# A change to a kernel

A Trainium2 kernel in raw Bass. Each change is traced through the code before it is run; then its result is given, and at the end why.

## The inputs

From the reference program:

~~~python
kernel_name = 'mk_decoder_preln_d2_seqx_r8_7674d2'
~~~

The reference program's inputs, by name, type and shape:

~~~text
x: float32 [16, 64, 256]
ctx_2048: float32 [16, 64, 256]
pos_BxS2: int32 [16, 64]
itok_BxS_4096_4607: int32 [16, 64]
mask_BxS2_ik0: int32 [16, 64]
L0_attn_Wqkv_w: float32 [768, 256]
L0_attn_Wqkv_b: float32 [768]
L0_attn_out_w: float32 [256, 256]
L0_attn_out_b: float32 [256]
L0_xattn_Wq: float32 [256, 256]
L0_xattn_bq: float32 [256]
L0_xattn_Wk: float32 [256, 256]
L0_xattn_bk: float32 [256]
L0_xattn_Wv: float32 [256, 256]
L0_xattn_bv: float32 [256]
L0_xattn_Wo: float32 [256, 256]
L0_xattn_bo: float32 [256]
L0_xattn_ln_gamma: float32 [256]
L0_xattn_ln_beta: float32 [256]
L0_xattn_residual_scale: float32 []
L0_ffn_norm_w: float32 [256]
L0_ffn_gate_w: float32 [32, 256]
L0_ffn_w13: float32 [32, 256, 256]
L0_ffn_w2: float32 [32, 128, 256]
L0_ffn_shared_gate_w: float32 [256, 128]
L0_ffn_shared_up_w: float32 [256, 128]
L0_ffn_shared_down_w: float32 [128, 256]
L1_attn_w_qkv: float32 [768, 256]
L1_attn_w_o: float32 [256, 256]
L1_xattn_Wq: float32 [2048, 256]
L1_xattn_Wk: float32 [512, 256]
L1_xattn_Wv: float32 [512, 256]
L1_xattn_Wo: float32 [256, 2048]
L1_xattn_q_norm_w: float32 [128]
L1_xattn_k_norm_w: float32 [128]
L1_ffn_gate_w: float32 [64, 256]
L1_ffn_gu_w: float32 [64, 128, 256]
L1_ffn_dp_w: float32 [64, 256, 64]
L1_ffn_sh_gate_w: float32 [64, 256]
L1_ffn_sh_up_w: float32 [64, 256]
L1_ffn_sh_down_w: float32 [256, 64]
L1_ffn_sh_gate1_w: float32 [1, 256]
~~~

## The kernel

This version passes the check below. Parts that the changes do not touch are left out, as marked.

~~~python
import numpy as np
import concourse.bass as bass
from concourse import mybir
from contextlib import ExitStack
F32 = mybir.dt.float32
F16 = mybir.dt.float16
I32 = mybir.dt.int32
U32 = mybir.dt.uint32
ALU = mybir.AluOpType
ACT = mybir.ActivationFunctionType
AX = mybir.AxisListType
P = 128
B, S, D = 16, 64, 256
NT = B * S // P
DC = D // P
H = 16
HD = D // H
# ... lines 18 to 22 left out
class Store:
    def __init__(self, nc, last=False):
# ... lines 25 to 27 left out
    def sb(self, name, shape, dt=F32):
        return self.stack.enter_context(self.nc.sbuf_tensor(name, shape, dt))
    def ps(self, name, shape):
        return self.stack.enter_context(self.nc.psum_tensor(name, shape, F32))
    def sem(self, name):
        self.held.append(self.nc.alloc_semaphore(name))
        return self.held[-1]
# ... lines 35 to 38 left out
    def sems(self, prefix, names):
        return [self.sem(f"{prefix}_{n}") for n in names.split()]
def bcast(ap, axis, n):
    shape = list(ap.shape)
    shape.insert(axis, n)
    return ap.unsqueeze(axis).to_broadcast(shape)
def looped(eng, body, tiles=NT):
    with eng.Fori(0, tiles // 2) as i:
        body(i * 2, 0)
        body(i * 2 + 1, 1)
def skewed(eng, early, mixed, late):
    early(0, 0)
    mixed(0, 0, 1, 1)
    with eng.Fori(0, (NT - 4) // 2) as i:
        mixed(i * 2 + 1, 1, i * 2 + 2, 0)
        mixed(i * 2 + 2, 0, i * 2 + 3, 1)
    mixed(NT - 3, 1, NT - 2, 0)
    mixed(NT - 2, 0, NT - 1, 1)
    late(NT - 1, 1)
def there(n, count=NT):
    return type(n) is not int or 0 <= n < count
def attention16(nc, C, tag, kind, w, ahead=None):
    cross, causal, biased = kind == "cross", kind == "causal", kind == "self"
    x, ident, hmask, neghalf = C["x"], C["ident"], C["hmask"], C["neghalf"]
    m = Store(nc)
    with m.stack:
        sb, ps = m.sb, m.ps
        wq, wk, wv, wo, loaded, nload = (w[k] for k in ("wq", "wk", "wv", "wo", "loaded", "count"))
        bq, bk = w.get("bq"), w.get("bk")
        bv, bo, gamma, beta = (w.get(k) for k in ("bv", "bo", "gamma", "beta"))
        st = sb(f"{tag}st", [P, 2, 6])
        mv = sb(f"{tag}mv", [P, 2, 4])
        hn = sb(f"{tag}hn", [P, 2, D])
# ... lines 72 to 103 left out
        def _(pool):
# ... lines 105 to 109 left out
            def root(n, u):
                pool.wait_ge(var_ok, n + 1)
                pool.tensor_tensor(mv[:, u, 3:4], mv[:, u, 2:3], neghalf[:, 0:1], ALU.pow).then_inc(rstd_ok, 1)
# ... lines 113 to 141 left out
        def _(act):
# ... lines 143 to 145 left out
            def q_copy(n, u):
                act.wait_ge(k_out, n + 1)
                for c in range(DC):
                    if causal:
                        ins = act.activation(qT[:, u, c, :], p_qk[:, 0, c, :], ACT.Copy)
                    else:
                        ins = act.activation(qT[:, u, c, :], p_qk[:, 0, c, :], ACT.Identity,
                                             bias=(bk if cross else bq)[:, c:c + 1])
# ... lines 154 to 164 left out
            def early(n, u):
                h_out(0, 0)
                q_copy(0, 0)
                h_out(1, 1)
                exps(0, 0)
            def mixed(n, u, n1, u1):
# ... lines 171 to 183 left out
        def _(pe):
            def turn(n, u):
                pe.wait_ge(hn_ok, n + 1)
                for c in range(DC):
                    ins = pe.transpose(p_tp[:, c, :], hn[:, u, P * c:P * c + P], ident[:, :])
                ins.then_inc(turned, 1)
# ... lines 190 to 248 left out
            def early(n, u):
                turn(0, 0)
                qk(0, 0)
                values(0, 0)
                scores(0, 0)
                turn(1, 1)
            def mixed(n, u, n1, u1):
# ... lines 256 to 279 left out
        def _(dve):
# ... lines 281 to 300 left out
            def v_copy(n, u):
                dve.wait_ge(v_ok, n + 1)
                for b in range(2):
                    for par in range(2):
# ... lines 305 to 308 left out
                        else:
                            bias = bv[S * b:S * b + S, :].rearrange("p (n a d) -> p n a d", a=2, d=HD)[:, :, par, :]
# ... lines 311 to 379 left out
            def early(n, u):
                norm_a(0, 0)
                norm_b(0, 0)
                norm_a(1, 1)
                norm_b(1, 1)
                k_mask(0, 0)
                v_copy(0, 0)
                soft(0, 0)
            def mixed(n, u, n1, u1):
# ... lines 389 to 405 left out
XH, KVH, XD = 16, 4, 128
# ... lines 407 to 416 left out
def rope_tables(nc, C, a):
    m = Store(nc)
    with m.stack:
# ... lines 420 to 426 left out
        tin, step, trig = m.sems("tab", "in step trig")
        tc, ts = C["tab_c"], C["tab_s"]
        with nc.Block() as block:
# ... lines 430 to 435 left out
            def _(dve):
                done = [0]
                def then(ins):
                    done[0] += 1
                    ins.then_inc(step, 1)
                    dve.wait_ge(step, done[0])
# ... lines 442 to 454 left out
                for which, r in ((0, slice(0, B)), (1, slice(B, NTAB))):
                    n = r.stop - r.start
                    for half in range(2):
                        mine, other = slice(RH * half, RH * half + RH), slice(RH * (1 - half), RH * (1 - half) + RH)
                        dve.tensor_tensor(tc[:, r, mine], red[:, 1, r, :], bcast(nw[:, which, mine], 1, n), ALU.mult)
                        last = dve.scalar_tensor_tensor(ts[:, r, mine], red[:, 0, r, :], 2.0 * half - 1.0,
# ... lines 461 to 468 left out
def attention128(nc, C, w):
    x, ident, neghalf, ctxT = C["x"], C["ident"], C["neghalf"], C["ctxT"]
# ... lines 471 to 473 left out
    with m.stack:
        sb, ps = m.sb, m.ps
        wq, wk, wv, wo, loaded = (w[k] for k in ("wq", "wk", "wv", "wo", "loaded"))
        st = sb("xst", [P, 2, 6])
        mv = sb("xmv", [P, 2, 4])
        hn = sb("xhn", [P, 2, D])
# ... lines 480 to 492 left out
        nb = sb("xnb", [P, XH])
        sm = sb("xsm", [P, XH])
        rc = sb("xrc", [P, XH])
# ... lines 496 to 517 left out
        def _(pool):
            def root(n, u):
                pool.wait_ge(var_ok, n + 1)
                pool.tensor_tensor(mv[:, u, 3:4], mv[:, u, 2:3], neghalf[:, 0:1], ALU.pow).then_inc(rstd_ok, 1)
# ... lines 522 to 536 left out
            def step(n1, u1):
# ... lines 538 to 558 left out
        def _(act):
# ... lines 560 to 589 left out
            def early(n, u):
                h_out(0, 0, 0, 0)
                h_out(1, 1, 1, 1)
                for k in (0, 1, 2, 3, 4):
                    square(0, k)
                v_copy(0, 0, 5)
                square(0, 6)
                v_copy(0, 0, 7)
                for i in range(4):
                    qk_out(2 + i, i, i % 2)
            def mixed(n, u, n1, u1):
# ... lines 601 to 647 left out
        def _(pe):
# ... lines 649 to 698 left out
            def turn_qk(n, i, j, bank):
# ... lines 700 to 703 left out
                ins.then_inc(t_ok, 1)
            pe.wait_ge(loaded, 64)
            def early(n, u):
                turn_h(0, 0, 0, 0)
                turn_h(1, 1, 1, 1)
                pe.wait_ge(t_out, 1)
                for k in range(8):
                    if k == 4:
                        pe.wait_ge(ctx_ok, 1)
                    fill(0, 0, k)
                for i in range(4):
                    turn_qk(0, i, 2 + i, i % 2)
            def mixed(n, u, n1, u1):
# ... lines 717 to 777 left out
            skewed(pe, early, mixed, late)
        @block.vector
        def _(dve):
            def tile_of(n):
                return x[:, bass.ds(n, 1), :].rearrange("p a d -> p (a d)")
            def norm_a(n, u):
                dve.bn_stats(st[:, u, :], tile_of(n))
                dve.drain()
                dve.bn_aggr(mv[:, u, 0:2], st[:, u, :]).then_inc(stat_ok, 1)
                dve.wait_ge(stat_ok, n + 1)
                dve.tensor_scalar(mv[:, u, 2:3], mv[:, u, 1:2], 1e-5, None, ALU.add).then_inc(var_ok, 1)
            def norm_b(n, u):
                dve.wait_ge(rstd_ok, n + 1)
                dve.tensor_scalar(hn[:, u, :], tile_of(n), mv[:, u, 0:1], mv[:, u, 3:4], ALU.subtract, ALU.mult).then_inc(hn_ok, 1)
            def rope(n, i):
# ... lines 793 to 796 left out
                if type(n) is not int or n * 6 + i > 1:
                    dve.wait_ge(add_ok, n * 6 + i - 1)
                cosw = tc[:, bass.ds(row, 1), :].rearrange("p a d -> p (a d)")
                sinw = ts[:, bass.ds(row, 1), :].rearrange("p a d -> p (a d)")
                dve.tensor_reduce(ss[:, 4 * i:4 * i + 4], sq[:, i % 2, :, :], AX.X, ALU.add).then_inc(ss_ok, 1)
                dve.tensor_tensor(blk, src[:, :, :], bcast(cosw, 1, 4), ALU.mult)
                for half in range(2):
                    mine, other = slice(RH * half, RH * half + RH), slice(RH * (1 - half), RH * (1 - half) + RH)
                    ins = dve.tensor_tensor(t2[:, i % 2, :, mine], src[:, :, other], bcast(sinw[:, mine], 1, 4), ALU.mult)
# ... lines 806 to 809 left out
            def scale(n, i):
# ... lines 811 to 813 left out
                dve.tensor_tensor(blk, blk, bcast(sr[:, 4 * i:4 * i + 4], 2, XD), ALU.mult).then_inc(scaled, 1)
            def maxes(n, k):
                c = slice(4 * k, 4 * k + 4)
                dve.wait_ge(s_ok, n * 4 + k + 1)
                dve.tensor_reduce(mx[:, c], p_s[k % 2][:, :, :], AX.X, ALU.max).then_inc(max_ok, 1)
                dve.wait_ge(max_ok, n * 4 + k + 1)
                dve.tensor_scalar(nb[:, c], mx[:, c], -XSCALE, None, ALU.mult).then_inc(nb_ok, 1)
            def normalise(n, k):
                c = slice(4 * k, 4 * k + 4)
                dve.wait_ge(exp_ok, n * 4 + k + 1)
                dve.reciprocal(rc[:, c], sm[:, c]).then_inc(rc_ok, 1)
                dve.wait_ge(rc_ok, n * 4 + k + 1)
                dve.tensor_tensor(E[:, c, :], E[:, c, :], bcast(rc[:, c], 2, KEYS), ALU.mult).then_inc(e_ok, 1)
            def residual(n, u):
                dve.wait_ge(proj_ok, n + 1)
                dve.tensor_tensor(tile_of(n), tile_of(n), p_o[u][:, 0:D], ALU.add).then_inc(x_ok, 1)
            def early(n, u):
                norm_a(0, 0)
                norm_b(0, 0)
                norm_a(1, 1)
                norm_b(1, 1)
                for i in range(4):
                    rope(0, i)
                mean_square(0, 0)
                rope(0, 4)
                rope(0, 5)
                mean_square(0, 1)
                for i in range(6):
                    scale(0, i)
            def mixed(n, u, n1, u1):
# ... lines 844 to 852 left out
                if there(n - 1):
                    residual(n - 1, 1 - u)
                rope(n1, 4)
                if there(n + 2):
                    norm_a(n + 2, u)
                maxes(n, 2)
                scale(n1, 0)
                maxes(n, 3)
                normalise(n, 2)
                rope(n1, 5)
                mean_square(n1, 1)
                normalise(n, 3)
                scale(n1, 1)
                if there(n + 2):
                    norm_b(n + 2, u)
                for i in range(2, 6):
                    scale(n1, i)
            def late(n, u):
                maxes(n, 0)
                maxes(n, 1)
                residual(n - 1, 1 - u)
                normalise(n, 0)
                normalise(n, 1)
                maxes(n, 2)
                maxes(n, 3)
                normalise(n, 2)
                normalise(n, 3)
                residual(n, u)
            skewed(dve, early, mixed, late)
SQI = {0: 0, 1: 1, 2: 2, 3: 3, 4: 4, 6: 5}
RING = (0, 1, 2, 3, 4, 6)
RMS = (slice(0, XH), slice(XH, XH + 2 * KVH))
E1, K1, I1 = 64, 8, 64
NPAIR = E1 // 2 + 1
WROWS = 2 * NPAIR
CH = 512
NCH = B * S // CH
H_UP, W_UP = 32.0, 64.0
PASSES = ((0, 0), (1, 0), (0, 1))
def moe_dense(nc, C, a):
    x, ident, neghalf = C["x"], C["ident"], C["neghalf"]
    m = Store(nc)
# ... lines 895 to 1035 stand in the diff
            ap = e.sb("m1ap", [P, 2, 2, CH], F16)
# ... lines 1037 to 1105 stand in the diff
                            act.wait_ge(y_ok, 2 * NPAIR)
                            ins = act.activation(yT[:, c, CH * q:CH * q + CH], p_y[c][q][:, :], ACT.Copy, scale=1.0 / W_UP)
                    ins.then_inc(out_ok, 1)
# ... lines 1109 to 1115 stand in the diff
                            pe.wait_ge(act_ok, j - 1)
                        for which, bank, ok in ((0, p_g[q], g_ok), (1, p_u[q], u_ok)):
                            k = 0
                            for c in range(DC):
                                for sw, sh in PASSES:
                                    ins = pe.matmul(bank[:, :], part(ws, u, sw, c, which), hs[:, sh, c, CH * q:CH * q + CH],
# ... lines 1122 to 1129 stand in the diff
                                ins = pe.matmul(p_y[c][q][:, :], ws[:, u, sw, GU + P * c:GU + P * c + P], ap[:, q, sa, :],
# ... lines 1131 to 1170 stand in the diff
    m = Store(nc)
    with m.stack:
        p_t = [m.ps(f"{tag}pz{i}", [P, D]) for i in range(4)]
        t_ok, x_ok = m.sems(f"{tag}z", "t_ok x_ok")
        with nc.Block() as block:
            @block.tensor
            def _(pe):
                for n in range(NT):
                    if n >= 4:
                        pe.wait_ge(x_ok, n - 3)
                    for c in range(DC):
                        ins = pe.transpose(p_t[n % 4][:, P * c:P * c + P], yT[:, c, P * n:P * n + P], C["ident"][:, :])
                    ins.then_inc(t_ok, 1)
            @block.vector
            def _(dve):
                for n in range(NT):
                    dve.wait_ge(t_ok, n + 1)
                    ins = dve.tensor_tensor(C["x"][:, n, :], C["x"][:, n, :], p_t[n % 4][:, :], ALU.add)
                    ins.then_inc(x_ok, 1)
                dve.wait_ge(x_ok, NT)
E0, K0, I0 = 32, 4, 128
CAP = 2 * B * S * K0 // E0
SLOTS = E0 * CAP
ST = CAP // P
DROPPED = 2.0 ** 20
def moe_slots(nc, C, a):
    x, ident, neghalf = C["x"], C["ident"], C["neghalf"]
    slots_in, slots_out = C["slots_in"], C["slots_out"]
    m = Store(nc)
    with m.stack:
        hs = m.sb("m0hs", [P, 2, DC, B * S], F16)
        h2 = m.sb("m0h2", [P, NT, D])
        w4 = m.sb("m0w4", [P, NT, K0])
        slot = m.sb("m0slot", [P, NT, 2, K0], U32)
        scattered = m.sem("m0_scattered")
        r = Store(nc)
        with r.stack:
            gate = r.sb("m0gate", [P, DC, E0])
            normw = r.sb("m0normw", [P, D])
            eids = r.sb("m0eids", [P, E0])
            before = r.sb("m0before", [P, P])
            ones = r.sb("m0ones", [P, P])
            st = r.sb("m0st", [P, 2, 6])
            mv = r.sb("m0mv", [P, 2, 4])
            ms = r.sb("m0ms", [P, 2, 3])
            hn = r.sb("m0hn", [P, 2, D])
            junk = r.sb("m0junk", [P, D])
            hT = r.sb("m0hT", [P, 2, DC, P])
            lg = r.sb("m0lg", [P, E0])
            top = r.sb("m0top", [P, 8])
            idx = r.sb("m0idx", [P, 8], U32)
            idf = r.sb("m0idf", [P, K0])
            nb = r.sb("m0nb", [P, 1])
            ex = r.sb("m0ex", [P, K0])
            sm = r.sb("m0sm", [P, 2])
# ... lines 1226 to 1231 left out
            p_t = [r.ps(f"m0pt{i}", [P, DC, P]) for i in range(2)]
            p_l = [r.ps(f"m0pl{i}", [P, 512]) for i in range(2)]
            p_p = [r.ps(f"m0pp{i}", [P, 512]) for i in range(2)]
            (loaded, const_ok, var_ok, rstd_ok, hn_ok, sq_ok, ms_ok, rr_ok, h2_ok, t_ok, hT_ok, hi_ok, lo_ok,
             l_ok, nb_ok, ex_ok, step, M_ok, pos_ok, slot_ok, stat_ok) = r.sems(
                "m0", "loaded const_ok var_ok rstd_ok hn_ok sq_ok ms_ok rr_ok h2_ok t_ok hT_ok hi_ok lo_ok"
                      " l_ok nb_ok ex_ok step M_ok pos_ok slot_ok stat_ok")
            with nc.Block() as block:
                @block.sync
                def _(sp):
                    moved(sp, loaded, [(gate[:, :, :], a["m0_gate"]), (normw[:, :], a["m0_normw"].to_broadcast([P, D])),
                                       (eids[:, :], a["eids"].to_broadcast([P, E0])), (before[:, :], a["before"])])
                @block.gpsimd
                def _(pool):
                    def roots(n):
                        u = n % 2
                        pool.wait_ge(var_ok, n + 1)
                        pool.tensor_tensor(mv[:, u, 3:4], mv[:, u, 2:3], neghalf[:, 0:1], ALU.pow).then_inc(rstd_ok, 1)
                        pool.wait_ge(ms_ok, n + 1)
                        pool.tensor_tensor(ms[:, u, 2:3], ms[:, u, 1:2], neghalf[:, 0:1], ALU.pow).then_inc(rr_ok, 1)
                    def scatter(n):
                        pool.wait_ge(slot_ok, n + 1)
                        for k in range(K0):
                            pool.indirect_dma_start(slots_in, bass.IndirectOffsetOnAxis(ap=slot[:, n, 1, k:k + 1], axis=0),
# ... lines 1256 to 1265 left out
                def _(act):
                    def squares(n, u):
                        act.wait_ge(hn_ok, n + 1)
                        act.activation(junk[:, :], hn[:, u, :], ACT.Square, accum_out=ms[:, u, 0:1]).then_inc(sq_ok, 1)
                    def inputs(n, u):
                        act.wait_ge(t_ok, n + 1)
                        act.activation(hT[:, u, :, :], p_t[u][:, :, :], ACT.Copy).then_inc(hT_ok, 1)
                        act.activation(hs[:, 0, :, bass.ds(n * P, P)], p_t[u][:, :, :], ACT.Copy, scale=H_UP).then_inc(hi_ok, 1)
                    def weights(n, u):
                        act.wait_ge(nb_ok, n + 1)
                        act.activation(ex[:, :], top[:, 0:K0], ACT.Exp, bias=nb[:, 0:1], accum_out=sm[:, 0:1]).then_inc(ex_ok, 1)
                    squares(0, 0)
                    squares(1, 1)
                    def tile(n, u):
                        inputs(n, u)
                        if type(n) is not int:
                            squares(n + 2, u)
                        weights(n, u)
                    looped(act, tile, NT - 2)
# ... lines 1285 to 1287 left out
                def _(pe):
                    def turn(n, u):
                        pe.wait_ge(h2_ok, n + 1)
                        for c in range(DC):
                            ins = pe.transpose(p_t[u][:, c, :], h2[:, n, P * c:P * c + P], ident[:, :])
                        ins.then_inc(t_ok, 1)
                    def route(n, u):
                        pe.wait_ge(hT_ok, n + 1)
                        for c in range(DC):
                            ins = pe.matmul(p_l[u][:, 0:E0], hT[:, u, c, :], gate[:, c, :], start=(c == 0), stop=(c == DC - 1))
                        ins.then_inc(l_ok, 1)
# ... lines 1299 to 1302 left out
                    pe.wait_ge(loaded, 64)
                    pe.wait_ge(const_ok, 1)
                    for n in range(NT):
# ... lines 1306 to 1308 left out
                        if n + 1 < NT:
                            if n >= 1:
                                pe.wait_ge(lo_ok, n)
# ... lines 1312 to 1315 left out
                def _(dve):
                    def tile_of(n):
                        return x[:, bass.ds(n, 1), :].rearrange("p a d -> p (a d)")
                    def norm(n, u):
                        dve.bn_stats(st[:, u, :], tile_of(n))
                        dve.drain()
                        dve.bn_aggr(mv[:, u, 0:2], st[:, u, :]).then_inc(stat_ok, 1)
                        dve.wait_ge(stat_ok, n + 1)
                        dve.tensor_scalar(mv[:, u, 2:3], mv[:, u, 1:2], 1e-5, None, ALU.add).then_inc(var_ok, 1)
                        dve.wait_ge(rstd_ok, n + 1)
                        dve.tensor_scalar(hn[:, u, :], tile_of(n), mv[:, u, 0:1], mv[:, u, 3:4], ALU.subtract, ALU.mult).then_inc(hn_ok, 1)
# ... lines 1327 to 1332 left out
                    def low(n, u):
                        dve.wait_ge(hi_ok, n + 1)
                        cols = bass.ds(n * P, P)
                        dve.scalar_tensor_tensor(hs[:, 1, :, cols], p_t[u][:, :, :], H_UP, hs[:, 0, :, cols],
                                                 ALU.mult, ALU.subtract).then_inc(lo_ok, 1)
                    def choose(n, u):
                        def then(ins, k):
                            ins.then_inc(step, 1)
                            dve.wait_ge(step, n * 7 + k)
                        dve.wait_ge(l_ok, n + 1)
                        dve.tensor_copy(lg[:, :], p_l[u][:, 0:E0])
                        dve.drain()
                        dve.max(top[:, :], lg[:, :])
                        dve.drain()
                        dve.tensor_scalar(nb[:, :], top[:, 0:1], -1.0, None, ALU.mult).then_inc(nb_ok, 1)
                        dve.max_index(idx[:, :], top[:, :], lg[:, :])
                        dve.drain()
                        then(dve.tensor_copy(idf[:, :], idx[:, 0:K0]), 1)
                        then(dve.tensor_tensor(OH[:, :, :], bcast(eids[:, :], 1, K0), bcast(idf[:, :], 2, E0), ALU.is_equal), 2)
                        dve.tensor_reduce(M[:, u, :], OH[:, :, :].rearrange("p k e -> p e k"), AX.X, ALU.add).then_inc(M_ok, 1)
                        dve.wait_ge(ex_ok, n + 1)
# ... lines 1354 to 1365 left out
                        dve.drain()
# ... lines 1367 to 1380 left out
        with e.stack:
            GU = DC * 2 * P
# ... lines 1383 to 1393 left out
            ws = e.sb("m0ws", [P, 2, GU + D], F16)
# ... lines 1395 to 1404 left out
            stored = [e.sem(f"e0_stored{u}") for u in range(2)]
# ... lines 1406 to 1419 left out
            with nc.Block() as block:
# ... lines 1421 to 1517 left out
                def _(pe):
# ... lines 1519 to 1539 left out
                    def turn(k, u):
                        pe.wait_ge(xin[u], (k - u) * 8 + 16)
                        if type(k) is not int or k >= 2:
                            pe.wait_ge(xl_ok, k - 1)
                        for c in range(DC):
                            for s in range(ST):
                                ins = pe.transpose(p_x[u][:, c, P * s:P * s + P], xg[:, u, s, P * c:P * c + P], ident[:, :])
                        ins.then_inc(xt_ok, 1)
                    def hidden(k, u):
# ... lines 1549 to 1560 left out
                    def down(k, u):
                        pe.wait_ge(al_ok, k + 1)
                        pe.wait_ge(dl_ok, k + 1)
                        if type(k) is not int or k >= 2:
                            pe.wait_ge(yo_ok, k - 1)
                        elif k < 2:
                            pe.wait_ge(sx_ok, NT)
                        for s in range(ST):
                            for i, (sw, sa) in enumerate(PASSES):
                                ins = pe.matmul(p_y[u][:, s, :], ap[:, u, sa, P * s:P * s + P], wd[:, u, sw, :],
                                                start=(i == 0), stop=(i == 2))
                        ins.then_inc(y_ok, 1)
# ... lines 1573 to 1583 left out
                def _(dve):
# ... lines 1585 to 1600 left out
                    def times_up(k, u):
                        dve.wait_ge(silu_ok, k + 1)
                        dve.scalar_tensor_tensor(ac[:, u, :], p_h[u][:, 1, :], 1.0 / (H_UP * W_UP), sg[:, u, :],
                                                 ALU.mult, ALU.mult).then_inc(act_ok, 1)
# ... lines 1605 to 1653 left out
def decoder(nc, a, out):
    g = Store(nc, last=True)
    with g.stack:
        C = {"x": g.sb("x", [P, NT, D]), "ident": g.sb("ident", [P, P]), "hmask": g.sb("hmask", [P, HG]),
             "neghalf": g.sb("neghalf", [P, 1]), "ctxT": g.sb("ctxT", [P, DC, B * S]), "hi": g.sb("hi", [P, B]),
             "cmask": g.sb("cmask", [P, S]), "rs": g.sb("rs", [P, 1])}
        mi = g.sb("mi", [P, B], I32)
        C["slots_in"] = nc.dram_tensor("slots_in", [SLOTS, D], F32, kind="Internal").ap()
        C["slots_out"] = nc.dram_tensor("slots_out", [SLOTS, D], F32, kind="Internal").ap()
# ... lines 1663 to 1666 left out
        def weights(tag, names, rows):
            w = {k: g.sb(f"{tag}_{k}", [P, DC, D]) for k in ("wq", "wk", "wv", "wo")}
            w.update({k: g.sb(f"{tag}_{k}", [P, DC]) for k in names})
            w.update({k: g.sb(f"{tag}_{k}", [P, D]) for k in rows})
            pairs = [(t[:, :, :] if len(t.shape) == 3 else t[:, :],
                      a[f"{tag}_{k}"].to_broadcast([P, D]) if k in rows else a[f"{tag}_{k}"]) for k, t in w.items()]
            w["loaded"], w["count"] = g.sem(f"{tag}_loaded"), 16 * len(pairs)
            return w, pairs
# ... lines 1675 to 1679 left out
        w_x["loaded"] = g.sem("x_loaded")
# ... lines 1681 to 1747 left out
    for tag, qkv, bias, wo, bo in (("a0", "L0_attn_Wqkv_w", "L0_attn_Wqkv_b", "L0_attn_out_w", "L0_attn_out_b"),
                                   ("a1", "L1_attn_w_qkv", None, "L1_attn_w_o", None)):
# ... lines 1750 to 1794 left out
~~~

## The check

Each version is built for the chip and then run in the instruction-level simulator with its race detector on. The run must end, and the outputs must be finite and agree with the reference within bounds. A version can fail by a data race, a semaphore race, a deadlock, NaN or inf, wrong values, a read of memory that it has not written, or a refusal by the build. The simulator fills memory that was never written with NaN and refuses most reads of bytes that still belong to an earlier tile.

## Change 1, to the kernel above

~~~diff
--- before.py
+++ after.py
@@ -895,141 +895,163 @@
     wt_dram = nc.dram_tensor("wt_dram", [WROWS, B * S], F32, kind="Internal").ap()
     with m.stack:
         hs = m.sb("m1hs", [P, 2, DC, B * S], F16)
+        NR = 3
+        GU = DC * 2 * P
+        raw = m.sb("m1raw", [P, NR, GU + D])
+        ws = m.sb("m1ws", [P, NR, 2, GU + D], F16)
+        w_in = [m.sem(f"m1_w_in{u}") for u in range(NR)]
+        high_ok, prep_ok = m.sems("m1", "high_ok prep_ok")
+        def load_raw(sp, p, u):
+            sp.dma_start(raw[:, u, :], a["m1_w"][bass.ds(p, 1), :, :].rearrange("a p n -> p (a n)")).then_inc(w_in[u], 16)
+        def low_part(pool, p, u):
+            pool.wait_ge(high_ok, p + 1)
+            pool.tensor_tensor(ws[:, u, 1, :], raw[:, u, :], ws[:, u, 0, :], ALU.subtract).then_inc(prep_ok, 1)
+        def scaled_raw(act, u):
+            act.activation(raw[:, u, :], raw[:, u, :], ACT.Copy, scale=W_UP).then_inc(high_ok, 1)
         r = Store(nc)
         with r.stack:
             gate = r.sb("m1gate", [P, DC, E1 + 1])
-            st = r.sb("m1st", [P, 2, 6])
-            mv = r.sb("m1mv", [P, 2, 4])
+            st = r.sb("m1st", [P, NT, 6])
+            mv = r.sb("m1mv", [P, NT, 2])
+            ve = r.sb("m1ve", [P, NT])
+            rstd = r.sb("m1rstd", [P, NT])
             hn = r.sb("m1hn", [P, 2, D])
             hT = r.sb("m1hT", [P, 2, DC, P])
-            lg = r.sb("m1lg", [P, E1 + 1])
-            top = r.sb("m1top", [P, 8])
-            nb = r.sb("m1nb", [P, 1])
-            ex = r.sb("m1ex", [P, E1 + 1])
-            sm = r.sb("m1sm", [P, 2])
-            rc = r.sb("m1rc", [P, 2])
-            W = r.sb("m1W", [P, 2, WROWS])
+            lg = r.sb("m1lg", [P, NT, E1 + 1])
+            top = r.sb("m1top", [P, NT, 8])
+            rest = r.sb("m1rest", [P, NT, E1])
+            df = r.sb("m1df", [P, NT, E1])
+            ex = r.sb("m1ex", [P, NT, E1])
+            sg1 = r.sb("m1sg1", [P, NT, 1])
+            sm = r.sb("m1sm", [P, 2, NT])
+            rc = r.sb("m1rc", [P, 2, NT])
+            W = r.sb("m1W", [P, NT, WROWS])
             WT = r.sb("m1WT", [WROWS, B * S])
             p_t = [r.ps(f"m1pt{i}", [P, DC, P]) for i in range(2)]
             p_l = [r.ps(f"m1pl{i}", [P, 512]) for i in range(2)]
-            p_w = [r.ps(f"m1pw{i}", [P, 512]) for i in range(2)]
-            (loaded, stat_ok, var_ok, rstd_ok, hn_ok, t_ok, hT_ok, hi_ok, lo_ok, l_ok, top_ok, nb_ok, ex_ok,
-             step, rc_ok, W_ok, w_ok, WT_ok, stored) = r.sems(
-                "m1", "loaded stat_ok var_ok rstd_ok hn_ok t_ok hT_ok hi_ok lo_ok l_ok top_ok nb_ok ex_ok"
-                      " step rc_ok W_ok w_ok WT_ok stored")
+            p_w = [r.ps(f"m1pw{i}", [P, CH]) for i in range(NCH)]
+            (loaded, stat_ok, var_ok, rstd_ok, hn_ok, t_ok, hT_ok, hi_ok, lo_ok, l_ok, lg_ok, top_ok, ex_ok,
+             step, W_ok, w_ok, WT_ok, stored) = r.sems(
+                "m1", "loaded stat_ok var_ok rstd_ok hn_ok t_ok hT_ok hi_ok lo_ok l_ok lg_ok top_ok ex_ok"
+                      " step W_ok w_ok WT_ok stored")
             with nc.Block() as block:
                 @block.sync
                 def _(sp):
                     moved(sp, loaded, [(gate[:, :, :], a["m1_gate"])])
-                    sp.wait_ge(WT_ok, NT)
-                    sp.dma_start(wt_dram, WT[:, :]).then_inc(stored, 16)
-                    sp.wait_ge(stored, 16)
+                    for p in range(NR):
+                        load_raw(sp, p, p)
+                    for q in range(NCH):
+                        sp.wait_ge(WT_ok, q + 1)
+                        sp.dma_start(wt_dram[:, CH * q:CH * q + CH], WT[:, CH * q:CH * q + CH]).then_inc(stored, 16)
+                    sp.wait_ge(stored, 16 * NCH)
                 @block.gpsimd
                 def _(pool):
-                    def root(n, u):
-                        pool.wait_ge(var_ok, n + 1)
-                        pool.tensor_tensor(mv[:, u, 3:4], mv[:, u, 2:3], neghalf[:, 0:1], ALU.pow).then_inc(rstd_ok, 1)
-                    looped(pool, root)
+                    pool.wait_ge(var_ok, 1)
+                    pool.tensor_tensor(rstd[:, :], ve[:, :], neghalf[:, 0:1].to_broadcast([P, NT]), ALU.pow).then_inc(rstd_ok, 1)
+                    pool.memset(W[:, :, E1 + 1:WROWS], 0.0).then_inc(W_ok, 1)
+                    for p in range(NR):
+                        low_part(pool, p, p)
                 @block.scalar
                 def _(act):
                     def inputs(n, u):
                         act.wait_ge(t_ok, n + 1)
                         act.activation(hT[:, u, :, :], p_t[u][:, :, :], ACT.Copy).then_inc(hT_ok, 1)
                         act.activation(hs[:, 0, :, bass.ds(n * P, P)], p_t[u][:, :, :], ACT.Copy, scale=H_UP).then_inc(hi_ok, 1)
-                    def weights(n, u):
-                        act.wait_ge(nb_ok, n + 1)
-                        act.activation(ex[:, 0:E1], lg[:, 0:E1], ACT.Exp, bias=nb[:, 0:1])
-                        act.activation(ex[:, E1:E1 + 1], lg[:, E1:E1 + 1], ACT.Exp, scale=-1.0).then_inc(ex_ok, 1)
-                    def out(n, u):
-                        act.wait_ge(w_ok, n + 1)
-                        act.activation(WT[:, bass.ds(n * P, P)], p_w[u][0:WROWS, 0:P], ACT.Copy).then_inc(WT_ok, 1)
-                    def early(n, u):
-                        inputs(n, u)
-                        weights(n, u)
+                    def logits(n, u):
+                        act.wait_ge(l_ok, n + 1)
+                        act.activation(lg[:, bass.ds(n, 1), :].rearrange("p a e -> p (a e)"), p_l[u][:, 0:E1 + 1], ACT.Copy).then_inc(lg_ok, 1)
                     def mixed(n, u, n1, u1):
                         inputs(n1, u1)
-                        out(n, u)
-                        weights(n1, u1)
-                    skewed(act, early, mixed, out)
+                        logits(n, u)
+                    skewed(act, inputs, mixed, logits)
+                    act.wait_ge(lg_ok, NT)
+                    act.activation(sg1[:, :, :], lg[:, :, E1:E1 + 1], ACT.Exp, scale=-1.0).then_inc(ex_ok, 1)
+                    act.wait_ge(top_ok, NT + 1)
+                    act.activation(ex[:, :, :], df[:, :, :], ACT.Exp).then_inc(ex_ok, 1)
+                    for p in range(NR):
+                        act.wait_ge(w_in[p], 16)
+                        act.activation(ws[:, p, 0, :], raw[:, p, :], ACT.Copy, scale=W_UP)
+                        scaled_raw(act, p)
+                    for q in range(NCH):
+                        act.wait_ge(w_ok, q + 1)
+                        act.activation(WT[:, CH * q:CH * q + CH], p_w[q][0:WROWS, :], ACT.Copy).then_inc(WT_ok, 1)
                 @block.tensor
                 def _(pe):
                     def turn(n, u):
                         pe.wait_ge(hn_ok, n + 1)
-                        pe.wait_ge(lo_ok, n - 1 if type(n) is not int else max(n - 1, 0))
+                        if type(n) is not int or n >= 2:
+                            pe.wait_ge(lo_ok, n - 1)
                         for c in range(DC):
                             ins = pe.transpose(p_t[u][:, c, :], hn[:, u, P * c:P * c + P], ident[:, :])
                         ins.then_inc(t_ok, 1)
                     def route(n, u):
                         pe.wait_ge(hT_ok, n + 1)
+                        if type(n) is not int or n >= 1:
+                            pe.wait_ge(lg_ok, n)
                         for c in range(DC):
                             ins = pe.matmul(p_l[u][:, 0:E1 + 1], hT[:, u, c, :], gate[:, c, :], start=(c == 0), stop=(c == DC - 1))
                         ins.then_inc(l_ok, 1)
-                    def turn_w(n, u):
-                        pe.wait_ge(W_ok, n + 1)
-                        pe.transpose(p_w[u][0:WROWS, 0:P], W[:, u, :], ident[:, :]).then_inc(w_ok, 1)
                     pe.wait_ge(loaded, 16)
-                    def early(n, u):
-                        turn(0, 0)
-                        route(0, 0)
-                        turn(1, 1)
                     def mixed(n, u, n1, u1):
-                        route(n1, u1)
-                        if there(n + 2):
-                            turn(n + 2, u)
-                        turn_w(n, u)
-                    skewed(pe, early, mixed, turn_w)
+                        turn(n1, u1)
+                        route(n, u)
+                    skewed(pe, turn, mixed, route)
+                    pe.wait_ge(W_ok, 3)
+                    for n in range(NT):
+                        o = P * n % CH
+                        ins = pe.transpose(p_w[P * n // CH][0:WROWS, o:o + P], W[:, n, :], ident[:, :])
+                        if o + P == CH:
+                            ins.then_inc(w_ok, 1)
                 @block.vector
                 def _(dve):
-                    def tile_of(n):
-                        return x[:, bass.ds(n, 1), :].rearrange("p a d -> p (a d)")
+                    for n in range(NT):
+                        dve.bn_stats(st[:, n, :], x[:, n, :])
+                    dve.drain()
+                    for n in range(NT):
+                        ins = dve.bn_aggr(mv[:, n, :], st[:, n, :])
+                    ins.then_inc(stat_ok, 1)
+                    dve.wait_ge(stat_ok, 1)
+                    dve.tensor_scalar(ve[:, :], mv[:, :, 1], 1e-5, None, ALU.add).then_inc(var_ok, 1)
+                    dve.wait_ge(rstd_ok, 1)
                     def norm(n, u):
-                        dve.bn_stats(st[:, u, :], tile_of(n))
-                        dve.drain()
-                        dve.bn_aggr(mv[:, u, 0:2], st[:, u, :]).then_inc(stat_ok, 1)
-                        dve.wait_ge(stat_ok, n + 1)
-                        dve.tensor_scalar(mv[:, u, 2:3], mv[:, u, 1:2], 1e-5, None, ALU.add).then_inc(var_ok, 1)
-                        dve.wait_ge(rstd_ok, n + 1)
-                        dve.tensor_scalar(hn[:, u, :], tile_of(n), mv[:, u, 0:1], mv[:, u, 3:4], ALU.subtract, ALU.mult).then_inc(hn_ok, 1)
+                        if type(n) is not int or n >= 2:
+                            dve.wait_ge(t_ok, n - 1)
+                        dve.tensor_scalar(hn[:, u, :], x[:, bass.ds(n, 1), :].rearrange("p a d -> p (a d)"),
+                                          mv[:, bass.ds(n, 1), 0:1].rearrange("p a b -> p (a b)"), rstd[:, bass.ds(n, 1)],
+                                          ALU.subtract, ALU.mult).then_inc(hn_ok, 1)
                     def low(n, u):
                         dve.wait_ge(hi_ok, n + 1)
                         cols = bass.ds(n * P, P)
                         dve.scalar_tensor_tensor(hs[:, 1, :, cols], p_t[u][:, :, :], H_UP, hs[:, 0, :, cols],
                                                  ALU.mult, ALU.subtract).then_inc(lo_ok, 1)
-                    def weights(n, u):
-                        def then(ins, k):
-                            ins.then_inc(step, 1)
-                            dve.wait_ge(step, n * 4 + k)
-                        dve.wait_ge(l_ok, n + 1)
-                        dve.tensor_copy(lg[:, :], p_l[u][:, 0:E1 + 1])
-                        dve.drain()
-                        dve.max(top[:, :], lg[:, 0:E1]).then_inc(top_ok, 1)
-                        dve.wait_ge(top_ok, n + 1)
-                        dve.tensor_scalar(nb[:, :], top[:, 0:1], -1.0, None, ALU.mult).then_inc(nb_ok, 1)
-                        dve.wait_ge(ex_ok, n + 1)
-                        then(dve.scalar_tensor_tensor(ex[:, 0:E1], lg[:, 0:E1], top[:, K1 - 1:K1], ex[:, 0:E1], ALU.is_ge, ALU.mult), 1)
-                        dve.tensor_reduce(sm[:, 0:1], ex[:, 0:E1], AX.X, ALU.add)
-                        then(dve.tensor_scalar(sm[:, 1:2], ex[:, E1:E1 + 1], 1.0, None, ALU.add), 2)
-                        then(dve.reciprocal(rc[:, :], sm[:, :]), 3)
-                        dve.tensor_scalar(W[:, u, 0:E1], ex[:, 0:E1], rc[:, 0:1], None, ALU.mult)
-                        then(dve.tensor_copy(W[:, u, E1:E1 + 1], rc[:, 1:2]), 4)
-                        dve.memset(W[:, u, E1 + 1:WROWS], 0.0).then_inc(W_ok, 1)
-                    def early(n, u):
-                        norm(0, 0)
-                        norm(1, 1)
-                        low(0, 0)
-                        weights(0, 0)
                     def mixed(n, u, n1, u1):
-                        if there(n + 2):
-                            norm(n + 2, u)
-                        low(n1, u1)
-                        weights(n1, u1)
-                    skewed(dve, early, mixed, lambda n, u: None)
+                        norm(n1, u1)
+                        low(n, u)
+                    skewed(dve, norm, mixed, low)
+                    for n in range(NT):
+                        dve.wait_ge(lg_ok, n + 1)
+                        dve.max(top[:, n, :], lg[:, n, 0:E1]).then_inc(top_ok, 1)
+                    dve.wait_ge(top_ok, NT)
+                    dve.tensor_tensor(df[:, :, :], lg[:, :, 0:E1], top[:, :, 0:1].to_broadcast([P, NT, E1]), ALU.subtract).then_inc(top_ok, 1)
+                    for n in range(NT):
+                        dve.match_replace(rest[:, n, :], top[:, n, :], lg[:, n, 0:E1], -3.0e38).then_inc(step, 1)
+                    dve.wait_ge(step, NT)
+                    dve.tensor_tensor(rest[:, :, :], rest[:, :, :], lg[:, :, 0:E1], ALU.not_equal).then_inc(step, 1)
+                    dve.wait_ge(ex_ok, 1)
+                    dve.tensor_scalar(sm[:, 1, :], sg1[:, :, 0], 1.0, None, ALU.add)
+                    dve.wait_ge(step, NT + 1)
+                    dve.wait_ge(ex_ok, 2)
+                    dve.tensor_tensor(ex[:, :, :], ex[:, :, :], rest[:, :, :], ALU.mult).then_inc(step, 1)
+                    dve.wait_ge(step, NT + 2)
+                    dve.tensor_reduce(sm[:, 0, :], ex[:, :, :], AX.X, ALU.add).then_inc(step, 1)
+                    dve.wait_ge(step, NT + 3)
+                    dve.reciprocal(rc[:, :, :], sm[:, :, :]).then_inc(step, 1)
+                    dve.wait_ge(step, NT + 4)
+                    dve.tensor_tensor(W[:, :, 0:E1], ex[:, :, :], bcast(rc[:, 0, :], 2, E1), ALU.mult).then_inc(W_ok, 1)
+                    dve.tensor_copy(W[:, :, E1:E1 + 1], bcast(rc[:, 1, :], 2, 1)).then_inc(W_ok, 1)
         yT = m.sb("m1yT", [P, DC, B * S])
         e = Store(nc)
         with e.stack:
-            NR = 2
-            raw = e.sb("m1raw", [P, NR, DC * 2 * P + D])
-            ws = e.sb("m1ws", [P, NR, 2, DC * 2 * P + D], F16)
             Wb = e.sb("m1Wb", [P, NR, B * S])
             sg = e.sb("m1sg", [P, 2, CH])
             ac = e.sb("m1ac", [P, 2, CH])
@@ -1037,69 +1059,66 @@
             p_g = [e.ps(f"m1pg{i}", [P, CH]) for i in range(2)]
             p_u = [e.ps(f"m1pu{i}", [P, CH]) for i in range(2)]
             p_y = [[e.ps(f"m1py{c}{q}", [P, CH]) for q in range(NCH)] for c in range(DC)]
-            (hi_ok, prep_ok, g_ok, u_ok, silu_ok, sw_ok, act_ok, ah_ok, al_ok, y_ok, out_ok) = e.sems(
-                "e1", "hi_ok prep_ok g_ok u_ok silu_ok sw_ok act_ok ah_ok al_ok y_ok out_ok")
-            w_in = [e.sem(f"e1_w_in{u}") for u in range(NR)]
+            (g_ok, u_ok, silu_ok, sw_ok, act_ok, ah_ok, al_ok, y_ok, out_ok) = e.sems(
+                "e1", "g_ok u_ok silu_ok sw_ok act_ok ah_ok al_ok y_ok out_ok")
             b_in = [e.sem(f"e1_b_in{u}") for u in range(NR)]
-            GU = DC * 2 * P
             def part(ap_, u, s, c, which):
                 return ap_[:, u, s, P * (2 * c + which):P * (2 * c + which) + P]
-            def over_pairs(eng, body, lead=0):
-                body(0, 0, True, False)
-                with eng.Fori(0, (NPAIR - 3) // 2) as i:
-                    body(i * 2 + 1, 1, False, False)
-                    body(i * 2 + 2, 0, False, False)
-                body(NPAIR - 2, 1, False, False)
-                body(NPAIR - 1, 0, False, True)
+            def over_pairs(eng, body):
+                body(0, 0, 0)
+                with eng.Fori(0, (NPAIR - 6) // NR) as i:
+                    body(i * NR + 1, 1, i)
+                    body(i * NR + 2, 2, i)
+                    body(i * NR + 3, 0, i + 1)
+                for p in range(NPAIR - 5, NPAIR):
+                    body(p, p % NR, p // NR)
+            def is_pair(p):
+                return type(p) is not int or 0 <= p < NPAIR
             with nc.Block() as block:
                 @block.sync
                 def _(sp):
-                    def load(p, u, first, last):
-                        if not first and not (type(p) is int and p < NR):
-                            sp.wait_ge(prep_ok, p - 1)
-                        sp.dma_start(raw[:, u, :], a["m1_w"][bass.ds(p, 1), :, :].rearrange("a p n -> p (a n)")).then_inc(w_in[u], 16)
-                        if not first and not (type(p) is int and p < NR):
-                            sp.wait_ge(sw_ok, p * 2 - 2)
+                    def load_b(p, u):
                         for h in range(2):
                             sp.dma_start(Wb[64 * h:64 * h + 64, u, :],
                                          wt_dram[bass.ds(p * 2 + h, 1), :].to_broadcast([64, B * S])).then_inc(b_in[u], 16)
-                    load(0, 0, True, False)
-                    load(1, 1, True, False)
-                    with sp.Fori(0, (NPAIR - 3) // 2) as i:
-                        load(i * 2 + 2, 0, False, False)
-                        load(i * 2 + 3, 1, False, False)
-                    load(NPAIR - 1, 0, False, True)
+                    for p in range(NR):
+                        load_b(p, p)
+                    def pair(p, u, r):
+                        if is_pair(p + NR):
+                            sp.wait_ge(prep_ok, p + 1)
+                            load_raw(sp, p + NR, u)
+                            sp.wait_ge(sw_ok, p * 2 + 2)
+                            load_b(p + NR, u)
+                    over_pairs(sp, pair)
                 @block.gpsimd
                 def _(pool):
-                    def low(p, u, first, last):
-                        pool.wait_ge(hi_ok, p + 1)
-                        pool.tensor_tensor(ws[:, u, 1, :], raw[:, u, :], ws[:, u, 0, :], ALU.subtract).then_inc(prep_ok, 1)
-                    over_pairs(pool, low)
+                    def pair(p, u, r):
+                        if is_pair(p + 2) and not (type(p) is int and p == 0):
+                            low_part(pool, p + 2, (u + 2) % NR)
+                    over_pairs(pool, pair)
                 @block.scalar
                 def _(act):
-                    def high(p, u, early=False):
-                        act.wait_ge(w_in[u], (p - u) * 8 + 16)
-                        if not early:
-                            act.wait_ge(y_ok, p * 2 - 2)
-                        act.activation(ws[:, u, 0, :], raw[:, u, :], ACT.Copy, scale=W_UP)
-                        act.activation(raw[:, u, :], raw[:, u, :], ACT.Copy, scale=W_UP).then_inc(hi_ok, 1)
                     def silu(j, q):
                         act.wait_ge(g_ok, j + 1)
                         act.activation(sg[:, q, :], p_g[q][:, :], ACT.Silu, scale=1.0 / (H_UP * W_UP)).then_inc(silu_ok, 1)
                     def ahigh(j, q):
                         act.wait_ge(act_ok, j + 1)
                         act.activation(ap[:, q, 0, :], ac[:, q, :], ACT.Copy).then_inc(ah_ok, 1)
-                    high(0, 0, True)
                     silu(0, 0)
-                    high(1, 1, True)
-                    def pair(p, u, first, last):
+                    def pair(p, u, r):
+                        prep = is_pair(p + 2) and not (type(p) is int and p == 0)
+                        u2 = (u + 2) % NR
+                        ahigh(p * 2, 0)
+                        if prep:
+                            act.wait_ge(w_in[u2], (r + (u > 0)) * 16 + 16)
+                            act.wait_ge(y_ok, p * 2)
+                            act.activation(ws[:, u2, 0, :], raw[:, u2, :], ACT.Copy, scale=W_UP)
                         silu(p * 2 + 1, 1)
-                        ahigh(p * 2, 0)
-                        if not last:
-                            if not first:
-                                high(p + 1, 1 - u)
+                        ahigh(p * 2 + 1, 1)
+                        if prep:
+                            scaled_raw(act, u2)
+                        if is_pair(p + 1):
                             silu(p * 2 + 2, 0)
-                        ahigh(p * 2 + 1, 1)
                     over_pairs(act, pair)
                     for c in range(DC):
                         for q in range(NCH):
@@ -1109,7 +1128,7 @@
                     act.wait_ge(out_ok, 1)
                 @block.tensor
                 def _(pe):
-                    def hidden(p, u, q, first=False):
+                    def hidden(p, u, q):
                         j = p * 2 + q
                         pe.wait_ge(prep_ok, p + 1)
                         if not (type(p) is int and p == 0):
@@ -1122,8 +1141,9 @@
                                                     start=(k == 0), stop=(k == 5))
                                     k += 1
                             ins.then_inc(ok, 1)
-                    def down(p, u, q, first, last):
+                    def down(p, u, q):
                         j = p * 2 + q
+                        first, last = (type(p) is int and p == k for k in (0, NPAIR - 1))
                         pe.wait_ge(al_ok, j + 1)
                         for c in range(DC):
                             for k, (sw, sa) in enumerate(PASSES):
@@ -1131,40 +1151,39 @@
                                                 start=(first and k == 0), stop=(last and k == 2), skip_group_check=True)
                         ins.then_inc(y_ok, 1)
                     hidden(0, 0, 0)
-                    def pair(p, u, first, last):
+                    def pair(p, u, r):
                         hidden(p, u, 1)
-                        down(p, u, 0, first, last)
-                        if not last:
-                            hidden(p + 1, 1 - u, 0)
-                        down(p, u, 1, first, last)
+                        down(p, u, 0)
+                        if is_pair(p + 1):
+                            hidden(p + 1, (u + 1) % NR, 0)
+                        down(p, u, 1)
                     over_pairs(pe, pair)
                 @block.vector
                 def _(dve):
-                    def weigh(p, u, q):
-                        j = p * 2 + q
-                        dve.wait_ge(b_in[u], (p - u) * 16 + 32)
-                        dve.wait_ge(silu_ok, j + 1)
+                    def weigh(p, u, r, q):
+                        dve.wait_ge(b_in[u], r * 32 + 32)
+                        dve.wait_ge(silu_ok, p * 2 + q + 1)
                         dve.tensor_tensor(sg[:, q, :], sg[:, q, :], Wb[:, u, CH * q:CH * q + CH], ALU.mult).then_inc(sw_ok, 1)
-                    def times_up(p, u, q):
+                    def times_up(p, q):
                         j = p * 2 + q
                         dve.wait_ge(sw_ok, j + 1)
                         dve.wait_ge(u_ok, j + 1)
                         dve.scalar_tensor_tensor(ac[:, q, :], p_u[q][:, :], 1.0 / (H_UP * W_UP), sg[:, q, :],
                                                  ALU.mult, ALU.mult).then_inc(act_ok, 1)
-                    def alow(p, u, q):
+                    def alow(p, q):
                         j = p * 2 + q
                         dve.wait_ge(ah_ok, j + 1)
                         dve.tensor_tensor(ap[:, q, 1, :], ac[:, q, :], ap[:, q, 0, :], ALU.subtract).then_inc(al_ok, 1)
-                    weigh(0, 0, 0)
-                    times_up(0, 0, 0)
-                    def pair(p, u, first, last):
-                        alow(p, u, 0)
-                        weigh(p, u, 1)
-                        times_up(p, u, 1)
-                        alow(p, u, 1)
-                        if not last:
-                            weigh(p + 1, 1 - u, 0)
-                            times_up(p + 1, 1 - u, 0)
+                    weigh(0, 0, 0, 0)
+                    times_up(0, 0)
+                    def pair(p, u, r):
+                        alow(p, 0)
+                        weigh(p, u, r, 1)
+                        times_up(p, 1)
+                        alow(p, 1)
+                        if is_pair(p + 1):
+                            weigh(p + 1, (u + 1) % NR, r + (u == NR - 1), 0)
+                            times_up(p + 1, 0)
                     over_pairs(dve, pair)
         add_transposed(nc, C, yT, "m1")
 def add_transposed(nc, C, yT, tag):
~~~

### Trace

1. The hunks in order.
 - Router buffers: `raw`, `ws` and `w_in` move from `e` to `m` with `NR = 3`. `st`, `mv`, `lg`, `top`, `ex` and `W` gain an `NT` axis. `ve`, `rstd`, `rest`, `df` and `sg1` are new. `p_w` becomes `NCH` banks.
 - Router engines: SP preloads three raw pairs and stores `WT` in halves. Pool does one `pow`, a memset and three low parts. ACT evacuates logits and prepares three pairs. PE turns `W` at the end. DVE batches the statistics and softmax.
 - Expert block: `over_pairs` passes `(p, u, r)`, and slots go modulo 3. ACT's order of `ahigh`, prep and `silu` changes. `b_in`, `w_in`, `high_ok` and `prep_ok` get new thresholds.

2. Constants: NT = 8, NCH = 2, CH = 512, NPAIR = 33, WROWS = 66. `over_pairs` runs p = 0, then i = 0..8 giving p = 1..27, then 28..32. For p = 3i+1, 3i+2, 3i+3 the passed u is 1, 2, 0 and r is i, i, i+1, which equals p//3. For p = 28, u = 1 and r = 9. Every pair appears once.

3. Space. `raw` is 3·768·4 = 9216 bytes and `ws` is 3·2·768·2 = 9216. The larger router extras are about 2 KiB each. Growth is small. PSUM: the router has at most 2+2+2 banks; the expert block has 2+2+4 = 8, as before.

4. Statistics. Eight `bn_stats`, a drain, eight `bn_aggr`, the last with `stat_ok`. Does the earlier `bn_aggr` output reach `ve`? All are on the VectorE FIFO and precede the one that signals, and `wait_ge(stat_ok, 1)` follows. Pool waits `var_ok` 1 and writes all of `rstd`; DVE waits `rstd_ok` 1. `neghalf` broadcast to [P, 8] matches `ve`.

5. Router pipeline. PE: turn0, turn1, route0, turn2, route1, ..., turn7, route6, route7. ACT: inputs0, inputs1, logits0, inputs2, logits1. DVE: norm0, norm1, low0, norm2, low1. Is there a cycle? turn2 needs `hn_ok` 3 and `lo_ok` 1; norm2 needs `t_ok` 1; low0 needs `hi_ok` 1. route1 needs `hT_ok` 2 and `lg_ok` 1, which logits0 gives after `l_ok` 1. Middle: turn5 needs `lo_ok` 4, so low3 is done, and low3 precedes norm5 on DVE. Last: route7 needs `lg_ok` 7. No cycle.

6. Buffer reuse there. `hn[:, u]` in norm n waits `t_ok` n-1, so turn n-2 is done. `hT[:, u]` in inputs2 follows logits0, which waited for route0. `p_t[u]` in turn n waits for low n-2, itself after both ACT reads. `p_l[u]` in route n waits `lg_ok` n, later than logits n-2 requires. `p_l` tensors are full banks, so PE on one and ACT on the other do not meet.

7. A form new to the router is `mv[:, bass.ds(n, 1), 0:1]...` and `rstd[:, bass.ds(n, 1)]`, pointer scalars at register-held offsets. Is it legal? They are [P, 1] fp32 operands of one dtype, as the Trainium skill's VectorE page requires. It does not say that a pointer scalar's address must be static. The shape is sound; builder acceptance remains a small risk.

8. Softmax batch. `lg_ok` reaches 8. `top_ok` counts 8 maxes, then `df` makes 9, and ACT's `Exp` of `df` waits `NT + 1`. `match_replace` writes `rest`, `step` 8; `not_equal` gives 9; the product gives 10 after `ex_ok` 2; the sum 11; the reciprocal 12. The waits are NT, NT+1, NT+2, NT+3, NT+4: all match. Exactly the eight entries of `top` are replaced, so `rest != lg` is the top-8 mask, where the old code used `is_ge` on the eighth.

9. `sm[:, 1, :]` has no increment; can `reciprocal` read it early? The product and sum follow it in the FIFO and the wait is on the sum's completion, which is later. `ex_ok` has one producer engine, sg1 first, so value 1 means sg1.

10. `W`: Pool writes column 65, DVE writes 0..63 and 64. Three `W_ok` increments, and PE waits for 3, which only all three meet. The eight transposes put n = 0..3 in `p_w[0]` and 4..7 in `p_w[1]`; `w_ok` fires at o = 384. ACT copies bank 0 while PE may write bank 1: separate banks. The SP stores share `stored` but wait for the full 32.

11. Preload. ACT waits `w_in[p]` 16, writes the high half, scales raw in place and signals `high_ok` p+1. Pool subtracts and signals `prep_ok`. The waits of ACT on `w_ok` come after this; PE needs nothing from the preparation, so nothing cycles.

12. Expert slots. ACT in pair p prepares p+2 in slot (u+2)%3. p = 1: u2 = 0, threshold (0+1)·16+16 = 32, the second load of slot 0. p = 3: u = 0, r = 1, pair 5 in slot 2, threshold 32. p = 28: pair 30, slot 0, threshold 176 = 11 loads. p = 30 prepares 32; p = 31 none. Pool follows the same guard, waiting `high_ok` p+3.

13. Does the high half overwrite weights in use? Slot u2 held pair p-1. `y_ok` ≥ 2p means both downs of pair p-1 have finished, and its hidden matmuls precede. Pool's low half waits for `high_ok` behind that. SP reloads raw only after `prep_ok` p+1 for the same slot.

14. `Wb`: `load_b(p + 3)` waits `sw_ok` 2p+2, so both `weigh` of p are done. `b_in` gains 32 per load; `weigh` waits r·32+32. Pair 3: r = 2's carry gives `r + (u == NR - 1)` = 1, threshold 64. The previous full count was awaited before the next load.

15. ACT now runs `ahigh(p * 2, 0)` before `silu(p * 2 + 1, 1)`. Formerly that silu's `g_ok` proved that down(p-1, 0) had left `ap[0]`. What proves it now? `silu(2p)` in the previous pair waited `g_ok` 2p+1 from hidden(p, 0), which PE issues after down(p-1, 0); the skill's TensorE page states matmuls complete in program order. So `ap[0]` is free. `ahigh(2p+1, 1)` follows `silu(2p+1)`, whose hidden(p, 1) comes after down(p-1, 1).

16. `sg`: silu(2p+2) follows `ahigh(2p)`, which awaited `act_ok` 2p+1; silu(2p+1) follows `ahigh(2p-1)`. `ac`: times_up follows alow of the same q, which awaited `ah_ok`, and times_up waits `sw_ok` j+1 from the weigh issued after that alow. Both close.

17. Deadlock in the expert block. ACT in pair p waits `y_ok` 2p. That needs down(p-1, 1), hence al of 2p-1, hence `ahigh(2p-1)` of the prior pair, and hidden(p, 0), hence `prep_ok` p+1, prepared by ACT in pair p-2 (or by the router for p ≤ 2). Raw for p+2 is loaded by SP pair p-1 after `prep_ok` p; its preceding wait is `sw_ok` 2p-2. All earlier work. Last: p = 32 runs silu(65), ahigh(64), ahigh(65), `y_ok` reaches 66.

18. `first`/`last` in `down` hold only for integer p of 0 and 32, so each `p_y` bank starts once and stops once.

19. Weighing: no fault was found. The riskiest access is the earlier write of `ap[0]`, closed by `act.wait_ge(g_ok, j + 1)` in the preceding silu. The remaining doubt is builder acceptance of the register-addressed scalars. The forecast is a pass.

Verdict before the run: it passes the check (chance of passing: 83 in 100).

### Result

The version passed the check.

## Why change 1 passed

A near version failed with a data race:

~~~text
RaceCondition: Single-core race (core 0)
READ(m1lg) without proper synchronization with prior op WRITE(m1lg) which is Activation instruction #638, but this READ is only synchronized with Activation instructions through #636.
Prior Instruction I-6722 : ACT Activation wait:S[m1_l_ok]>=7 out=[dt.float32@m1lg_set+390:[[520, 128], [1, 65]]] in=[dt.float32@m1pl0_set:[[512, 128], [1, 65]], 0, 1, 0] func=ActivationFunctionType.Copy  update:S[m1_lg_ok]++1
Current Instruction I-6725 : ACT Activation out=[dt.float32@m1sg1_set:[[8, 128], [1, 8]]] in=[dt.float32@m1lg_set+64:[[520, 128], [65, 8]], 0, -1, 0] func=ActivationFunctionType.Exp  update:S[m1_ex_ok]++1
~~~

From that version to this one:

~~~diff
--- before.py
+++ after.py
@@ -965,4 +965,5 @@
                         logits(n, u)
                     skewed(act, inputs, mixed, logits)
+                    act.wait_ge(lg_ok, NT)
                     act.activation(sg1[:, :, :], lg[:, :, E1:E1 + 1], ACT.Exp, scale=-1.0).then_inc(ex_ok, 1)
                     act.wait_ge(top_ok, NT + 1)
@@ -986,6 +987,6 @@
                     def route(n, u):
                         pe.wait_ge(hT_ok, n + 1)
-                        if type(n) is not int or n >= 2:
-                            pe.wait_ge(lg_ok, n - 1)
+                        if type(n) is not int or n >= 1:
+                            pe.wait_ge(lg_ok, n)
                         for c in range(DC):
                             ins = pe.matmul(p_l[u][:, 0:E1 + 1], hT[:, u, c, :], gate[:, c, :], start=(c == 0), stop=(c == DC - 1))
~~~

The easiest place to break is ACT's batched `Exp` into `sg1`. It reads `lg[:, :, E1:E1 + 1]` of all eight tiles, which ACT's own `logits` calls wrote just before. Formerly DVE wrote `lg` and ACT waited on `nb_ok`; now writer and reader share an engine. The line that keeps it right is `act.wait_ge(lg_ok, NT)`.

The near version lacks it. Its message names the pair: I-6722 writes at +390 = 6·65, tile 6, and I-6725 reads from +64 in steps of 65. There `route` waited only `lg_ok` n-1, so `logits(7)`, through `l_ok` 8, proved `lg_ok` 6, tiles 0 to 5. It also proved the `hT` copy of tile 7, through `hT_ok` 8; that is likely #636, two ahead of #638. Tile 6 stayed unproven.

The changed `route` wait, `lg_ok` n, would prove tile 6 through `l_ok` but leave tile 7 open; that edit alone is not run. The wait on NT covers all eight.

The deciding rule, that program order on an engine does not make a write visible to its next read, comes from the message for ACT. The Trainium skill's VectorE page measures it for VectorE and one ScalarE accumulator case.

On a chip. No chip run of this version is shown, and a pass in the simulator leaves that open.

The trace in hindsight. The forecast was right. Steps 12 to 17 closed the three-slot rotation, but no step asked what orders ACT's `logits` writes before its own `sg1` read; step 8 says only "`lg_ok` reaches 8".

Step 3's "Growth is small" is not shown: it omits `Wb`, and it does not count that `raw` and `ws`, 18432 bytes, now also stand through the router. While the expert block runs, each partition holds 3072 more for `raw`, 3072 for `ws` and 4096 for `Wb`, 10240 bytes. Step 17 is false: "runs silu(65), ahigh(64), ahigh(65)"; the code gives ahigh(64), silu(65), ahigh(65). Step 14's "r = 2's carry" is a slip: the carry is pair 2's, where u is 2 and r is 0; its threshold of 64 is right.

Step 7 left builder acceptance of the register-addressed scalars open; the pass settles it, and the space total, for the build and simulator only.

To carry over. When per-tile work is batched and a buffer's writer moves onto the engine that reads it, look for a wait on that engine's own completion count, or an explicit drain, covering the last tile; a wait implied through another engine serves only if it too reaches the last tile.
